# A change to a kernel

A Trainium2 kernel in raw Bass. Each change is traced through the code before it is run; then its result is given, and at the end why.

## The inputs

From the reference program:

~~~python
kernel_name = 'mk_sandwich_d1_jaxref_r4_8cb6d6'
_drawn_inputs = setup_inputs
def setup_inputs(seed: int=0):
    np.random.seed(seed)
    _w = jnp.asarray
    def _L0_attn_setup():
        import jax, jax.numpy as jnp
        import numpy as np
        B, S, H, NH, MRP = (4, 256, 256, 16, 64)
        DK = H // NH
        VOCAB = 2 * MRP + 1
        def _rel_idx(seq_len):
            r = jnp.arange(seq_len)
            dist = r[None, :] - r[:, None]
            return jnp.clip(dist, -MRP, MRP) + MRP
        key = jax.random.key(seed)
        ks = jax.random.split(key, 12)
        sc = 1.0 / np.sqrt(H)
        inp = {'x': jax.random.normal(ks[0], (B, S, H), jnp.float32), 'mask': jnp.ones((B, S), jnp.int32), 'Wq': jax.random.normal(ks[1], (H, H), jnp.float32) * sc, 'bq': jnp.zeros((H,), jnp.float32), 'Wk': jax.random.normal(ks[2], (H, H), jnp.float32) * sc, 'bk': jnp.zeros((H,), jnp.float32), 'Wv': jax.random.normal(ks[3], (H, H), jnp.float32) * sc, 'bv': jnp.zeros((H,), jnp.float32), 'Wo': jax.random.normal(ks[4], (H, H), jnp.float32) * sc, 'bo': jnp.zeros((H,), jnp.float32), 'embK': jax.random.normal(ks[5], (VOCAB, DK), jnp.float32), 'embV': jax.random.normal(ks[6], (VOCAB, DK), jnp.float32)}
        return inp
    _L0_attn_in = _L0_attn_setup()
    def _L0_ffn_setup():
        import jax, jax.numpy as jnp
        import numpy as np
        THRESH_FACTOR = 0.7
        def ternary_quantize(w):
            delta = THRESH_FACTOR * jnp.mean(jnp.abs(w))
            return jnp.where(w > delta, 1.0, jnp.where(w < -delta, -1.0, 0.0)).astype(w.dtype)
        key = jax.random.key(seed)
        k1, k2, k3 = jax.random.split(key, 3)
        B, S, D_IN, D_OUT = (8, 1024, 256, 256)
        inp = {'input': jax.random.normal(k1, (B, S, D_IN), dtype=jnp.float32), 'weight': jax.random.normal(k2, (D_OUT, D_IN), dtype=jnp.float32) * (1.0 / np.sqrt(D_IN)), 'alpha': jnp.ones((1,), dtype=jnp.float32), 'bias': jax.random.normal(k3, (D_OUT,), dtype=jnp.float32) * (1.0 / np.sqrt(D_IN))}
        return inp
    _L0_ffn_in = _L0_ffn_setup()
    _d = {'L0_attn_x': _L0_attn_in['x'], 'L0_attn_mask': _L0_attn_in['mask'], 'L0_attn_Wq': _L0_attn_in['Wq'], 'L0_attn_bq': _L0_attn_in['bq'], 'L0_attn_Wk': _L0_attn_in['Wk'], 'L0_attn_bk': _L0_attn_in['bk'], 'L0_attn_Wv': _L0_attn_in['Wv'], 'L0_attn_bv': _L0_attn_in['bv'], 'L0_attn_Wo': _L0_attn_in['Wo'], 'L0_attn_bo': _L0_attn_in['bo'], 'L0_attn_embK': _L0_attn_in['embK'], 'L0_attn_embV': _L0_attn_in['embV'], 'L0_ffn_weight': _L0_ffn_in['weight'], 'L0_ffn_alpha': _L0_ffn_in['alpha'], 'L0_ffn_bias': _L0_ffn_in['bias']}
    _x0 = _d['L0_attn_x']
    _d['L0_attn_x'] = jax.random.normal(jax.random.fold_in(jax.random.key(seed), 1), (8, 1024, 256), dtype=_x0.dtype)
    del _x0
    return _d
def setup_inputs(seed=0):
    import zlib
    import numpy as np
    out = dict(_drawn_inputs(seed))
    spreads = {'L0_attn_bq': (0.0, 0.1),
     'L0_attn_bk': (0.0, 0.8),
     'L0_attn_bv': (0.0, 0.1),
     'L0_attn_bo': (0.0, 0.1)}
    factors = {'L0_ffn_bias': 8.0}
    for name, (base, spread) in spreads.items():
        noise = np.random.default_rng([zlib.crc32(name.encode()), seed]).standard_normal(out[name].shape)
        drawn = base * np.exp(spread * noise) if base else spread * noise
        out[name] = jnp.asarray(drawn.astype(out[name].dtype))
    for name, factor in factors.items():
        out[name] = (out[name] * factor).astype(out[name].dtype)
    return out
~~~

## The kernel

This version passes the check below. Parts that the changes do not touch are left out, as marked.

~~~python
from contextlib import ExitStack
import numpy as np
import concourse.bass as bass
# ... lines 4 to 9 stand in the diff
P = 128
B, S, H = 8, 1024, 256
NH, D, MRP = 16, 16, 64
VOCAB = 2 * MRP + 1
T = S // P
# ... lines 15 to 22 stand in the diff
ROWS = FAR + 2
QDROWS = SPLIT + 6
CHUNK = 2
NCHUNK = T // CHUNK
CT = CHUNK * P
WIN = 2 * P
HALF = P // 2
FW, GW = P, HALF
PW = FW + GW
SLOT = WIN + HALF
VW = D + 1
QG = 8
NQG = P // QG
EXT = P + WIN - 1
EPS = 1e-5
LOWEST = -3.0e38
QRING, BRING, VRING = 4, 3, 3
class Sem:
    def __init__(self, handle):
        self.handle, self.value = handle, 0
# ... lines 43 to 45 left out
class Queue:
    def __init__(self, done):
        self.items, self.done, self.seen = [], done, {}
    def wait(self, after):
        for sem, value in after:
            if self.seen.get(sem, 0) < value:
                self.seen[sem] = value
                self.items.append(lambda e, s=sem.handle, v=value: e.wait_ge(s, v))
    def do(self, f, after=(), signal=True):
        self.wait(after)
        if signal:
            tok = self.done.up(1)
            self.items.append(lambda e: f(e).then_inc(self.done.handle, 1))
            return tok
        self.items.append(f)
        return None
    def dma(self, out, in_, sem, after=()):
        self.wait(after)
        tok = sem.up(16)
        self.items.append(lambda e: e.dma_start(out, in_).then_inc(sem.handle, 16))
        return tok
# ... lines 67 to 70 left out
    band = [k for k in (t - 1, t, t + 1) if 0 <= k < T]
# ... lines 72 to 75 left out
    first = max(P * t - HALF, 0)
# ... lines 77 to 79 left out
        side = "L" if k < P * t else "C" if k < P * t + P else "R"
# ... lines 81 to 88 left out
def build(nc, a, out):
    ctx = ExitStack()
    with ctx:
        def sb(name, shape, dt=F32):
            return ctx.enter_context(nc.sbuf_tensor(name, shape, dt))
# ... lines 94 to 99 left out
        oacc = ps("oacc", 512)
        misc = [ps(f"misc{i}", 512) for i in range(2)]
        ident = sb("ident", [P, P])
        ones = sb("ones", [P, P])
        wq, wk, wv, wo, wf = (sb(n, [P, 2, H]) for n in ("wq", "wk", "wv", "wo", "wf"))
        bq, bk = sb("bq", [P, G]), sb("bk", [P, G])
        vbase = sb("vbase", [P, 2, H])
        bo, bf = sb("bo", [P, H]), sb("bf", [P, H])
        alpha = sb("alpha", [P, 1])
        relmask, relsum = sb("relmask", [P, QG]), sb("relsum", [P, D])
        headmask, kfar = sb("headmask", [P, HG]), sb("kfar", [P, 2])
        farw = sb("farw", [P, 2, HG])
        partmask = sb("partmask", [SPLIT, 3])
        embk6 = sb("embk6", [SPLIT, VOCAB])
        bandtab = [sb(f"bandtab{i}", [SPLIT, PW], BF16) for i in range(2)]
        reltab = sb("reltab", [P, WIN, D])
# ... lines 116 to 123 stand in the diff
        praw = sb("praw", [P, HG, PW])
        wx = sb("wx", [P, HG, 512])
        wy = sb("wy", [P, 4, 512])
# ... lines 127 to 134 stand in the diff
        attn = sb("attn", [P, T, H])
        xc = sb("xc", [P, CHUNK, H])
        xnT = sb("xnT", [P, 2, CT])
# ... lines 138 to 144 stand in the diff
        ybuf = [sb(f"ybuf{i}", [P, H]) for i in range(2)]
# ... lines 146 to 160 stand in the diff
        POOL = Queue(sem("pool_done"))
        SP = Queue(sem("sp_done"))
        s_const, s_zero, s_x = sem("s_const"), sem("s_zero"), sem("s_x")
        s_chunk = {w: [[sem(f"s_{w}{i}_{c}") for c in range(NCHUNK)] for i in range(2)] for w in ("qd", "far", "kd")}
        s_ks = [[sem(f"s_ks{i}_{c}") for c in range(NCHUNK)] for i in range(2)]
        s_q = [sem(f"s_q{i}") for i in range(QRING)]
        s_nmw, s_nm = [sem(f"s_nmw{i}") for i in range(2)], [sem(f"s_nm{i}") for i in range(2)]
        s_bw, s_br = [sem(f"s_bw{i}") for i in range(2)], [sem(f"s_br{i}") for i in range(BRING)]
        s_xt, s_out = [sem(f"s_xt{i}") for i in range(2)], [sem(f"s_out{i}") for i in range(2)]
        def load(dst, src):
            return SP.dma(dst, src, s_const)
        for t_, n in ((wq, "WqT"), (wk, "WkT"), (wv, "WvT"), (wo, "WoT"), (wf, "WfT")):
            load(t_[:], a[n].rearrange("(i p) o -> p i o", p=P))
        for t_, n in ((ident, "ident"), (bq, "bq"), (bk, "bk"), (relmask, "relmask"), (relsum, "relsum"),
                      (headmask, "headmask"), (kfar, "kfar"), (partmask, "partmask"), (embk6, "embk6")):
            load(t_[:], a[n])
        for t_, n in ((vb_raw, "bv"), (bo[:], "bo"), (bf[:], "bf"), (alpha[:], "alpha")):
            load(t_, a[n].partition_broadcast(P))
        load(vbase[:], a["efarV"].partition_broadcast(P))
        load(relbase[:], a["relbase"].partition_broadcast(P))
        ext = a["extV"]
        consts = load(reltab[:].rearrange("p n d -> p (n d)"), bass.AP(ext.tensor, 0, [[D, P], [1, WIN * D]]))
        ones_set = POOL.do(lambda e: e.memset(ones[:], 1.0))
# ... lines 184 to 207 stand in the diff
                                  [consts])
        for i in range(2):
# ... lines 210 to 216 stand in the diff
                [consts, (DVE.done, DVE.done.value)])
            if c == 0:
                continue
            for part in range(3):
                prev = DVE.do(lambda e, tab=tab: e.tensor_copy(qp[0][0:SPLIT, 0, 0:PW], bt_f[0:SPLIT, 0:PW]), [prev])
                keep = bandtab[tab]
                if part == 0:
                    prev = DVE.do(lambda e, k=keep: e.tensor_scalar(
                        bt_p[0:SPLIT, 0:PW], qp[0][0:SPLIT, 0, 0:PW], partmask[:, 0:1], None, ALU.mult), [prev])
                else:
                    prev = DVE.do(lambda e, i=part: e.scalar_tensor_tensor(
                        bt_p[0:SPLIT, 0:PW], qp[0][0:SPLIT, 0, 0:PW], partmask[:, i:i + 1],
                        bt_p[0:SPLIT, 0:PW], ALU.mult, ALU.add), [prev])
                prev = DVE.do(lambda e: e.tensor_tensor(bt_f[0:SPLIT, 0:PW], bt_f[0:SPLIT, 0:PW],
                                                        qp[0][0:SPLIT, 0, 0:PW], ALU.subtract), [prev])
            tab_ready = DVE.do(lambda e, k=keep: e.tensor_copy(k[:, :], bt_p[0:SPLIT, 0:PW]), [prev])
        prev = DVE.do(lambda e: e.tensor_reduce(small[:, 0:1], wf[:], AX.XY, ALU.add, apply_absolute_value=True), [consts])
        prev = PE.do(lambda e: e.matmul(misc[0][:, 0:1], ones[:], small[:, 0:1], start=True, stop=True),
                     [prev, ones_set])
        prev = DVE.do(lambda e: e.tensor_scalar(small[:, 1:2], misc[0][:, 0:1], 1.0 / (H * H), 0.7, ALU.mult, ALU.mult), [prev])
        prev = DVE.do(lambda e: e.tensor_scalar(small[:, 2:3], small[:, 1:2], -1.0, None, ALU.mult), [prev])
        above, below = zbuf[0], zbuf[1]
        for i in range(2):
            DVE.do(lambda e, i=i: e.tensor_scalar(above[:], wf[:, i, :], small[:, 1:2], None, ALU.is_gt), [prev])
            prev = DVE.do(lambda e, i=i: e.tensor_scalar(below[:], wf[:, i, :], small[:, 2:3], None, ALU.is_lt), [prev])
            prev = DVE.do(lambda e, i=i: e.tensor_tensor(above[:], above[:], below[:], ALU.subtract), [prev])
            wf_ready = prev = DVE.do(lambda e, i=i: e.tensor_scalar(wf[:, i, :], above[:], alpha[:, 0:1], None, ALU.mult), [prev])
        bank = {"n": 0, "free": [wf_ready, v_ones]}
        def small_bank():
            i = bank["n"] % 2
            bank["n"] += 1
# ... lines 248 to 254 stand in the diff
            for i, s_ in enumerate(srcs):
                prev = DVE.do(lambda e, s_=s_, i=i: e.bn_stats(stats[k][:, i, :], s_), after + ln_used[k])
# ... lines 257 to 271 stand in the diff
        xrow = a["x"].rearrange("(b c i p) h -> b c p i h", b=B, c=NCHUNK, i=CHUNK)
        st = {"xc": [], "xnT": [], "qf": [], "qp": [], "fp": [], "qres": []}
        q_loaded, k_loaded, v_written, v_read = {}, {}, {}, {}
        chunk_written = {}
# ... lines 276 to 287 stand in the diff
                        tr = PE.do(lambda e, ih=ih, i=i, m=m: e.matmul(
                            m[:, ih * CT + i * P:ih * CT + (i + 1) * P], xc[:, i, ih * P:(ih + 1) * P], ident[:],
                            start=True, stop=True, is_transpose=True), [loc["xn"], free, consts])
                st["xc"] = [tr]
# ... lines 292 to 298 stand in the diff
                        mm = PE.do(lambda e, g=g, ih=ih, m=m: e.matmul(
# ... lines 300 to 358 stand in the diff
                        ev = DVE.do(lambda e, side=side, ring=ring, g=g, n=n, m=m: e.tensor_tensor(
                            ring[n % VRING][:, c * CHUNK:(c + 1) * CHUNK, :, 0:D].rearrange("p i h d -> p i h d"),
                            m[:, 0:CHUNK * H].rearrange("p (i g h d) -> p g i h d", i=CHUNK, g=G, h=HG)[:, g],
                            vbase[:, side:side + 1, g * P:(g + 1) * P].rearrange("p a (h d) -> p a h d", h=HG)
                            .broadcast_to([P, CHUNK, HG, D]), ALU.add),
# ... lines 364 to 370 stand in the diff
            return [q_loaded[s] for s in range(b * G * T, (b + 1) * G * T)][-QRING:] + \
                   [k_loaded[b * G + g, c] for g in range(G) for c in range(NCHUNK)]
        tok = {}
        def get(*key):
            return [tok[key]] if key in tok else []
        def load_k(n):
            b, g = divmod(n, G)
            for c in range(NCHUNK):
                k_loaded[n, c] = SP.dma(ks[n % 2][0:SPLIT, :, c * CT:(c + 1) * CT], kd[b % 2][g, :, :, c * CT:(c + 1) * CT],
                                        s_ks[n % 2][c], chunk_written[b, c] + [v_ones] + get("st_done", (n - 1) * T - 1))
        def load_q(s):
            n, t = divmod(s, T)
            b, g = divmod(n, G)
# ... lines 384 to 392 stand in the diff
            i = s % QRING
            i_, m, free = small_bank()
            for j in range(2):
                h = 2 * pair + j
                for half in range(2):
                    mm = PE.do(lambda e, h=h, j=j, half=half, m=m: e.matmul(
                        m[HALF * half:HALF * (half + 1), j * PW:(j + 1) * PW],
                        ql[i][0:SPLIT, h, HALF * half:HALF * (half + 1)], bandtab[half][:], start=True, stop=True),
                        [q_loaded[s], tab_ready, free], signal=j == 1)
            ev = ACTQ.do(lambda e, m=m: e.activation(praw[:, 2 * pair:2 * pair + 2, :].rearrange("p h c -> p (h c)"),
                                                     m[:, 0:2 * PW], ACT.Copy), [mm] + get("bw", s - 1))
            freed(i_, ev)
# ... lines 405 to 429 stand in the diff
            i, k, mx = s % QRING, ks[n % 2], maxes[s % 2]
            first = True
            kin = [k_loaded[n, c] for c in range(NCHUNK)] if t == 0 and h == 0 else []
            u = s * HG + h
            for c, key, length, side in score_pieces(t):
                after = [q_loaded[s]] + kin + get("max", u - 1, c // 512)
                last = c + length in (512, S)
                if side == "C":
                    for half, q_ in ((0, qr[i]), (1, ql[i])):
                        r = slice(HALF * half, HALF * (half + 1))
                        mm = PE.do(lambda e, r=r, q_=q_, c=c, key=key, length=length: e.matmul(
                            scores[r, c:c + length], q_[0:FAR, h, r], k[0:FAR, h, key:key + length],
                            start=True, stop=True), after, signal=last and half == 1)
                else:
# ... lines 444 to 448 left out
                    full0 = mm
            width, off = window(t)
            bcol = h * SLOT + off
            mxfree = get("negmax", s - 2)
            DVE.do(lambda e: e.tensor_tensor_reduce(
                junk[u % 2][:, 0:width], scores[:, 0:width], band[s % BRING][:, bcol:bcol + width], 1.0, LOWEST,
                ALU.add, ALU.max, mx[:, h, 0:1]), [full0, tok["br", s]] + mxfree + get("max", u - 1, 1) + [tab_ready])
            tok["max", u, 0] = DVE.do(lambda e: e.tensor_reduce(mx[:, h, 1:2], scores[:, width:512], AX.X, ALU.max))
            tok["max", u, 1] = DVE.do(lambda e: e.tensor_reduce(mx[:, h, 2:3], scores[:, 512:S], AX.X, ALU.max), [mm])
        def max_reduce(s):
            tok["negmax", s] = DVE.do(lambda e: e.tensor_reduce(negmax[s % 2][:], maxes[s % 2][:], AX.X, ALU.max, negate=True),
                                      [tok["max", s * HG + HG - 1, 1]] + get("nmT", s - 2))
        def max_rows(s):
            i_, m, free = small_bank()
# ... lines 463 to 478 stand in the diff
            n, t = divmod(s, T)
            i, k = s % QRING, ks[n % 2]
            tiles = tile_layout(t)[0 if kind == "X" else 1]
            j = bankT["n"] % 3
            bankT["n"] += 1
            m = logitsT[j]
            after = [tok["nm", s], q_loaded[s]] + get("exp", bankT["n"] - 4)
            for c, kt in enumerate(tiles):
                lhs = k[0:ROWS, h, kt * P:(kt + 1) * P]
                band_tile = kind == "X" and abs(kt - t) <= 1
                last = c == len(tiles) - 1
                if kt == t:
                    for half, q_ in ((0, qr[i]), (1, ql[i])):
                        mm = PE.do(lambda e, c=c, half=half, q_=q_, lhs=lhs: e.matmul(
# ... lines 493 to 506 left out
            if kind == "X":
                dst, free = wx[:, h, :], get("rel", s - 1) + get("pvX", s - 1, h // 4)
            else:
                dst = wy[:, h % 4, :]
                free = get("pvY", s - 1, 1) if h < 4 else get("pvY", s, 0)
            e_ = ACTQ.do(lambda e: e.activation(dst, m[:], ACT.Exp), [mm] + free)
            tok["exp", bankT["n"] - 1] = e_
            exp_tok[s, h, kind] = e_
        def weighted(s, blk, kind):
            n, t = divmod(s, T)
            tiles = tile_layout(t)[0 if kind == "X" else 1]
            VL, VR = vl[n % VRING], vr[n % VRING]
            after = [exp_tok[s, 4 * blk + j, kind] for j in range(4)] + v_written[n]
# ... lines 520 to 537 stand in the diff
                tok["pv_all", s] = mm
        def relative(s, part):
            t = s % T
            tiles = tile_layout(t)[0]
            i_, m, free = small_bank()
            after = [exp_tok[s, h, "X"] for h in range(HG)] + [free, reltab_ready]
            for gq in range(NQG // 2):
                q0 = (part * NQG // 2 + gq) * QG
                near = [kt for kt in ((t - 1, t) if q0 < HALF else (t, t + 1)) if 0 <= kt < T]
                for x, kt in enumerate(near):
                    n0 = P * (kt - t) - (q0 + QG - 1) + (EXT // 2)
                    c = tiles.index(kt) * P + q0
                    mm = PE.do(lambda e, n0=n0, c=c, gq=gq, x=x, m=m, near=near: e.matmul(
# ... lines 551 to 591 left out
        otile = out.rearrange("(n p) h -> n p h", p=P)
        last_tile = {}
# ... lines 594 to 605 left out
        def linear(srcT, w, bias, dst, after, dst_free):
            i_, m, free = small_bank()
            for ih in range(2):
                mm = PE.do(lambda e, ih=ih, m=m: e.matmul(m[:, 0:H], srcT[:, ih, :], w[:, ih, :], start=ih == 0, stop=ih == 1),
                           after + [free], signal=ih == 1)
            ev = DVE.do(lambda e, m=m: e.tensor_tensor(dst[:], m[:, 0:H], bias[:], ALU.add), [mm] + dst_free)
            freed(i_, ev)
            return mm, ev
        def tail_attT(b, t):
            r = b * T + t
            tok["att_read", b, t], tok["attT", r] = transposed(attn[:, t, :], attT, [tok["norm", (b * G + 1) * T + t]],
                                                               get("wo", r - 1))
        def tail_wo(b, t):
# ... lines 619 to 631 stand in the diff
            tok["x1tr", r], tok["x1T", r] = transposed(xn1, x1T, [tok["xn1", r]], get("ff", r - 1))
        def tail_ff(b, t):
# ... lines 634 to 655 stand in the diff
            b, g = divmod(n, G)
            z = s * HG
            if t == 0:
                at(z - 18, load_k, n)
            at(z - 24, load_q, s)
            for pair in range(HG // 2):
                at(z - 20 + pair, band_raw, s, pair)
            at(z - 16, band_write, s)
            at(z - 15, band_read, s)
            for h in range(HG):
# ... lines 666 to 671 stand in the diff
                    at(o + j // 2, weights, s, 4 * blk + j, "X")
                at(o + 2, weights, s, 4 * blk, "Y")
                at(o + 2, weights, s, 4 * blk + 1, "Y")
                at(o + 3, weighted, s, blk, "X")
                at(o + 3, weights, s, 4 * blk + 2, "Y")
                at(o + 3, weights, s, 4 * blk + 3, "Y")
                at(o + 5, weighted, s, blk, "Y")
            at(z + 6, relative, s, 0)
            at(z + 7, relative, s, 1)
            at(z + 8, relative_sum, s)
            at(z + 9, out_copy, s)
# ... lines 683 to 698 stand in the diff
                SP.run(e)
            @block.gpsimd
            def _(e):
                POOL.run(e)
            @block.tensor
            def _(e):
                PE.run(e)
            @block.vector
            def _(e):
                DVE.run(e)
            @block.scalar
            def _(e):
                ACTQ.run(e)
# ... lines 712 to 717 left out
    order = np.arange(H).reshape(G, HG, D).transpose(0, 2, 1).reshape(-1)
# ... lines 719 to 748 left out
~~~

## The check

Each version is built for the chip and then run in the instruction-level simulator with its race detector on. The run must end, and the outputs must be finite and agree with the reference within bounds. A version can fail by a data race, a semaphore race, a deadlock, NaN or inf, wrong values, a read of memory that it has not written, or a refusal by the build. The simulator fills memory that was never written with NaN and refuses most reads of bytes that still belong to an earlier tile.

## Change 1, to the kernel above

~~~diff
--- before.py
+++ after.py
@@ -4,6 +4,7 @@
 from concourse import mybir
 F32 = mybir.dt.float32
 BF16 = mybir.dt.bfloat16
+I32 = mybir.dt.int32
 ALU = mybir.AluOpType
 ACT = mybir.ActivationFunctionType
 AX = mybir.AxisListType
@@ -15,8 +16,8 @@
 G = 2
 HG = NH // G
 STEPS = B * G * T
-QPARTS = (0, 1, 2, 0, 1, 0)
-KPARTS = (0, 0, 0, 1, 1, 2)
+QPARTS = (0, 0, 0, 1, 1, 2)
+KPARTS = (1, 0, 2, 0, 1, 0)
 NB = len(QPARTS)
 SPLIT = NB * D
 FAR = SPLIT + 3
@@ -116,8 +117,8 @@
         relbase = sb("relbase", [P, 2, D])
         small = sb("small", [P, 8])
         ks = [sb(f"ks{i}", [ROWS, HG, S], BF16) for i in range(2)]
-        ql = [sb(f"ql{i}", [ROWS, HG, P], BF16) for i in range(QRING)]
-        qr = [sb(f"qr{i}", [ROWS, HG, P], BF16) for i in range(QRING)]
+        qs = [sb(f"qs{i}", [ROWS, 2, HG, P], BF16) for i in range(QRING)]
+        ql, qr = ([q_[:, side] for q_ in qs] for side in range(2))
         vl = [sb(f"vl{i}", [P, T, HG, VW]) for i in range(VRING)]
         vr = [sb(f"vr{i}", [P, T, HG, VW]) for i in range(VRING)]
         band = [sb(f"band{i}", [P, HG * SLOT + HALF]) for i in range(BRING)]
@@ -127,8 +128,7 @@
         junk = [sb(f"junk{i}", [P, WIN], BF16) for i in range(2)]
         maxes = [sb(f"maxes{i}", [P, HG, 3]) for i in range(2)]
         negmax = [sb(f"negmax{i}", [P, HG]) for i in range(2)]
-        nmT = sb("nmT", [HG, P])
-        nm1, nm2 = sb("nm1", [HG, P], BF16), sb("nm2", [HG, P], BF16)
+        nm = sb("nm", [HG, 2, P], BF16)
         relout = sb("relout", [P, 2, 512])
         oT = sb("oT", [P, 2, P])
         rsum = sb("rsum", [P, HG])
@@ -138,7 +138,7 @@
         qf = sb("qf", [P, G, CT])
         qres = sb("qres", [P, G, CT])
         qp = [sb(f"qp{i}", [P, G, CT], BF16) for i in range(3)]
-        fp = [sb(f"fp{i}", [2 * HG, G, CT], BF16) for i in range(3)]
+        fp = sb("fp", [2 * HG, 3, G, CT], BF16)
         attT, x1T = sb("attT", [P, 2, P]), sb("x1T", [P, 2, P])
         vb_raw = attT[:].rearrange("p i t -> p (i t)")
         xt = [sb(f"xt{i}", [P, H]) for i in range(2)]
@@ -146,15 +146,14 @@
         x1 = [sb(f"x1_{i}", [P, H]) for i in range(2)]
         xn1 = sb("xn1", [P, H])
         zbuf = [sb(f"zbuf{i}", [P, H]) for i in range(2)]
-        stats = [sb(f"stats{i}", [P, CHUNK, 6]) for i in range(3)]
-        mv = [sb(f"mv{i}", [P, CHUNK, 2]) for i in range(3)]
-        rs = [sb(f"rs{i}", [P, 5, CHUNK]) for i in range(3)]
+        stats = [sb(f"stats{i}", [P, CHUNK, 6]) for i in range(4)]
+        mv = [sb(f"mv{i}", [P, CHUNK, 2]) for i in range(4)]
+        rs = [sb(f"rs{i}", [P, 4, CHUNK]) for i in range(4)]
         qd = [nc.dram_tensor(f"qd{i}", [G, QDROWS, HG, S], BF16).ap() for i in range(2)]
         kd = [nc.dram_tensor(f"kd{i}", [G, SPLIT, HG, S], BF16).ap() for i in range(2)]
-        FP_, GP_ = 2 * P, P
-        fs = [nc.dram_tensor(f"fs{i}", [HG, P, FP_], F32) for i in range(2)]
-        gs = [nc.dram_tensor(f"gs{i}", [HG, P, GP_], F32) for i in range(2)]
-        nmd = [nc.dram_tensor(f"nmd{i}", [2, HG, P], BF16).ap() for i in range(2)]
+        BROW = HALF + PW + P
+        bs = [nc.dram_tensor(f"bs{i}", [HG, P, BROW], F32) for i in range(2)]
+        nmd = [nc.dram_tensor(f"nmd{i}", [HG, 2, P], BF16) for i in range(2)]
         PE = Queue(sem("pe_done"))
         DVE = Queue(sem("dve_done"))
         ACTQ = Queue(sem("act_done"))
@@ -184,24 +183,20 @@
         cleared = []
         for t_ in band:
             cleared.append(POOL.do(lambda e, t_=t_: e.memset(t_[:], 0.0)))
-        zero_src = band[0][:, 0:FP_]
-        zeroed = []
         for i in range(2):
-            for dst, w in ((fs[i], FP_), (gs[i], GP_)):
-                for h in range(HG):
-                    zeroed.append(SP.dma(dst.ap()[h], zero_src[:, 0:w], s_zero, [cleared[0]]))
-        zeroed = [zeroed[-1]]
+            zeroed = [SP.dma(bs[i].ap().rearrange("h p c -> p h c"),
+                             band[0][:, 0:BROW].rearrange("p (h c) -> p h c", h=1).broadcast_to([P, HG, BROW]),
+                             s_zero, [cleared[0]])]
         for t_ in vl + vr:
             DVE.do(lambda e, t_=t_: e.memset(t_[:, :, :, D:VW], 1.0))
         for t_ in ks:
             DVE.do(lambda e, t_=t_: e.memset(t_[SPLIT:ROWS, :, :], 1.0))
         v_ones = DVE.do(lambda e: e.memset(oacc[:], 0.0))
         reltab_ready = None
-        for i in range(2):
-            hp = P * i
-            reltab_ready = POOL.do(lambda e, i=i, hp=hp: e.tensor_tensor(
-                reltab[:, hp:hp + P, :], reltab[:, hp:hp + P, :],
-                relbase[:, i:i + 1, :].broadcast_to([P, P, D]), ALU.subtract), [consts])
+        for i, (n0, n1) in enumerate(((0, HALF + P), (HALF + P, WIN))):
+            reltab_ready = POOL.do(lambda e, i=i, n0=n0, n1=n1: e.tensor_tensor(
+                reltab[:, n0:n1, :], reltab[:, n0:n1, :],
+                relbase[:, i:i + 1, :].broadcast_to([P, n1 - n0, D]), ALU.subtract), [consts])
         vbase_ready = None
         for i in range(2):
             vbase_ready = POOL.do(lambda e, i=i: e.tensor_tensor(vbase[:, i, :], vbase[:, i, :], vb_raw, ALU.add),
@@ -210,7 +205,7 @@
             farw_ready = DVE.do(lambda e, i=i: e.tensor_scalar(farw[:, i, :], headmask[:], kfar[:, i:i + 1], None,
                                                                ALU.mult), [consts])
         bt_f, bt_p = ybuf[1], ybuf[0]
-        jobs = [(0, 0, FW, 0, VOCAB - 1), (0, FW, GW, 0, 0), (1, 0, FW, 0, 0), (1, FW, GW, HALF, VOCAB - 1)]
+        jobs = [(0, 0, GW, 0, 0), (0, GW, FW, 0, VOCAB - 1), (1, 0, FW, 0, 0), (1, FW, GW, HALF, VOCAB - 1)]
         for tab, c, n, r, base in jobs:
             prev = DVE.do(lambda e, c=c, n=n, r=r, base=base: e.tensor_scalar(
                 bt_f[0:SPLIT, c:c + n], embk6[:, r:r + n], embk6[:, base:base + 1], None, ALU.subtract),
@@ -248,7 +243,7 @@
             return i, misc[i], bank["free"][i]
         def freed(i, tok):
             bank["free"][i] = tok
-        ln_used = [[] for _ in range(3)]
+        ln_used = [[] for _ in range(4)]
         def inv_std(k, srcs, after):
             n = len(srcs)
             r = rs[k]
@@ -257,15 +252,18 @@
             for i in range(n):
                 prev = DVE.do(lambda e, i=i: e.bn_aggr(mv[k][:, i, :], stats[k][:, i, :]), [prev])
             prev = DVE.do(lambda e: e.tensor_scalar(r[:, 0, 0:n], mv[k][:, 0:n, 1], EPS, None, ALU.add), [prev])
-            prev = ACTQ.do(lambda e: e.activation(r[:, 1, 0:n], r[:, 0, 0:n], ACT.Ln), [prev])
-            prev = ACTQ.do(lambda e: e.activation(r[:, 2, 0:n], r[:, 1, 0:n], ACT.Exp, scale=-0.5), [prev])
-            prev = POOL.do(lambda e: e.tensor_tensor(r[:, 3, 0:n], r[:, 0, 0:n], r[:, 2, 0:n], ALU.mult), [prev])
-            prev = POOL.do(lambda e: e.tensor_tensor(r[:, 3, 0:n], r[:, 3, 0:n], r[:, 2, 0:n], ALU.mult), [prev])
-            prev = POOL.do(lambda e: e.tensor_scalar(r[:, 3, 0:n], r[:, 3, 0:n], -0.5, 1.5, ALU.mult, ALU.add), [prev])
-            prev = POOL.do(lambda e: e.tensor_tensor(r[:, 4, 0:n], r[:, 3, 0:n], r[:, 2, 0:n], ALU.mult), [prev])
+            v, h_, y, w_ = (r[:, j, 0:n] for j in range(4))
+            POOL.do(lambda e: e.tensor_scalar(h_, v, -0.5, None, ALU.mult), [prev])
+            prev = POOL.do(lambda e: e.tensor_scalar(y.bitcast(I32), v.bitcast(I32), -0.5, float(0x5f3759df),
+                                                     ALU.mult, ALU.add))
+            for _ in range(3):
+                prev = POOL.do(lambda e: e.tensor_tensor(w_, y, y, ALU.mult), [prev])
+                prev = POOL.do(lambda e: e.tensor_tensor(w_, w_, h_, ALU.mult), [prev])
+                prev = POOL.do(lambda e: e.tensor_scalar(w_, w_, 1.5, None, ALU.add), [prev])
+                prev = POOL.do(lambda e: e.tensor_tensor(y, y, w_, ALU.mult), [prev])
             return prev
         def normed(q, k, i, dst, src, after):
-            tok = q.do(lambda e: e.tensor_scalar(dst, src, mv[k][:, i, 0:1], rs[k][:, 4, i:i + 1],
+            tok = q.do(lambda e: e.tensor_scalar(dst, src, mv[k][:, i, 0:1], rs[k][:, 2, i:i + 1],
                                                  ALU.subtract, ALU.mult), after)
             ln_used[k] = [tok]
             return tok
@@ -276,12 +274,15 @@
         def prep(b, c):
             buf = b % 2
             loc = {}
-            def stage0():
-                got = SP.dma(xc[:], xrow[b, c], s_x, st["xc"])
-                r = inv_std(0, [xc[:, i, :] for i in range(CHUNK)], [got])
+            helper = DVE if b == 0 else POOL
+            def load_x():
+                loc["x"] = SP.dma(xc[:], xrow[b, c], s_x, st["xc"])
+            def normalise():
+                loc["rs"] = inv_std(0, [xc[:, i, :] for i in range(CHUNK)], [loc["x"]])
+            def normalised():
                 for i in range(CHUNK):
-                    loc["xn"] = normed(POOL, 0, i, xc[:, i, :], xc[:, i, :], [r])
-            def stage1():
+                    loc["xn"] = normed(helper, 0, i, xc[:, i, :], xc[:, i, :], [loc["rs"]])
+            def transpose_x():
                 i_, m, free = small_bank()
                 for ih in range(2):
                     for i in range(CHUNK):
@@ -292,7 +293,7 @@
                 loc["xnT"] = ACTQ.do(lambda e, m=m: e.activation(xnT[:].rearrange("p i t -> p (i t)"), m[:, 0:2 * CT],
                                                                 ACT.Copy), [tr] + st["xnT"])
                 freed(i_, loc["xnT"])
-            def project(w, bias, parts, dram, rows, name):
+            def project(w, bias):
                 i_, m, free = small_bank()
                 for g in range(G):
                     for ih in range(2):
@@ -300,59 +301,65 @@
                             m[:, g * CT:(g + 1) * CT], w[:, ih, g * P:(g + 1) * P], xnT[:, ih, :],
                             start=ih == 0, stop=ih == 1), [loc["xnT"], free], signal=ih == 1)
                 for g in range(G):
-                    ev = ACTQ.do(lambda e, g=g, m=m: e.activation(qf[:, g, :], m[:, g * CT:(g + 1) * CT], ACT.Identity,
-                                                                  bias=bias[:, g:g + 1]), [mm] + st["qf"])
+                    for dst, used in ((qf, st["qf"]), (qp[0], st["qp"])):
+                        ev = ACTQ.do(lambda e, g=g, m=m, dst=dst: e.activation(
+                            dst[:, g, :], m[:, g * CT:(g + 1) * CT], ACT.Identity, bias=bias[:, g:g + 1]), [mm] + used)
                 freed(i_, ev)
-                src, after = qf, [ev] + st["qp"]
+                prev = helper.do(lambda e: e.tensor_tensor(qres[:], qf[:], qp[0][:], ALU.subtract), [ev] + st["qres"])
+                st["qf"] = [prev]
+                prev = helper.do(lambda e: e.tensor_copy(qp[1][:], qres[:]), [prev] + st["qp"])
+                prev = helper.do(lambda e: e.tensor_tensor(qp[2][:], qres[:], qp[1][:], ALU.subtract), [prev])
+                st["qres"] = [prev]
+                loc["split"] = prev
+                return ev
+            def write(parts, dram, rows, name):
+                s_ = s_chunk[name][buf][c]
                 for k in range(3):
-                    cp = POOL.do(lambda e, src=src, k=k: e.tensor_copy(qp[k][:], src[:]), after)
-                    if k < 2:
-                        sub = POOL.do(lambda e, src=src, k=k: e.tensor_tensor(qres[:], src[:], qp[k][:], ALU.subtract),
-                                      [cp] + st["qres"])
-                        src, after = qres, [sub]
-                st["qf"], st["qres"] = [sub], [cp]
-                s_ = s_chunk[name][buf][c]
-                old = chunk_reads(b - 2)
-                for r, k in enumerate(parts):
-                    w_ = POOL.dma(bass.AP(dram[buf].tensor, r * D * HG * S + c * CT,
-                                          [[S, P], [rows * HG * S, G], [1, CT]]), qp[k][:], s_, [cp] + old)
+                    at_ = [r for r in range(NB) if parts[r] == k]
+                    step = at_[1] - at_[0] if len(at_) > 1 else 1
+                    for g in range(G):
+                        w_ = SP.dma(bass.AP(dram[buf].tensor, (g * rows + at_[0] * D) * HG * S + c * CT,
+                                            [[S, P], [step * D * HG * S, len(at_)], [1, CT]]),
+                                    qp[k][:, g:g + 1, :].broadcast_to([P, len(at_), CT]), s_,
+                                    [loc["split"]] + chunk_reads(b - 2))
                 st["qp"] = [w_]
                 chunk_written.setdefault((b, c), []).append(w_)
-                return ev
-            def stage2():
-                loc["q"] = project(wq, bq, QPARTS, qd, QDROWS, "qd")
-            def stage2b():
+            def project_q():
+                loc["q"] = project(wq, bq)
+            def write_q():
+                write(QPARTS, qd, QDROWS, "qd")
+            def far_rows():
                 i_, m, free = small_bank()
                 mm = PE.do(lambda e, m=m: e.matmul(m[0:2 * HG, 0:G * CT], farw[:].rearrange("p a h -> p (a h)"),
                                                    qf[:].rearrange("p g t -> p (g t)"), start=True, stop=True),
                            [loc["q"], farw_ready, free])
                 st["qf"] = st["qf"] + [mm]
                 fv = qres[0:2 * HG, :, :]
-                ev = DVE.do(lambda e, m=m: e.tensor_copy(fv.rearrange("p g t -> p (g t)"), m[0:2 * HG, 0:G * CT]),
-                            [mm] + st["qres"])
+                mv_ = m[0:2 * HG, 0:G * CT].rearrange("p (g t) -> p g t", g=G)
+                cp = DVE.do(lambda e: e.tensor_copy(fp[:, 0], mv_), [mm] + st["fp"])
+                ev = DVE.do(lambda e: e.tensor_tensor(fv, mv_, fp[:, 0], ALU.subtract), [cp] + st["qres"])
                 freed(i_, ev)
-                prev = ev
-                for k in range(3):
-                    cp = POOL.do(lambda e, k=k: e.tensor_copy(fp[k][:], fv), [prev] + st["fp"])
-                    if k < 2:
-                        prev = POOL.do(lambda e, k=k: e.tensor_tensor(fv, fv, fp[k][:], ALU.subtract), [cp])
-                st["qres"] = [cp]
-                s_ = s_chunk["far"][buf][c]
-                for k in range(3):
-                    w_ = POOL.dma(bass.AP(qd[buf].tensor, (SPLIT + 2 * k) * HG * S + c * CT,
-                                          [[S, 2 * HG], [QDROWS * HG * S, G], [1, CT]]), fp[k][:], s_, [cp])
+                cp = helper.do(lambda e: e.tensor_copy(fp[:, 1], fv), [ev])
+                loc["far"] = helper.do(lambda e: e.tensor_tensor(fp[:, 2], fv, fp[:, 1], ALU.subtract), [cp])
+                st["qres"] = [loc["far"]]
+            def write_far():
+                for g in range(G):
+                    w_ = SP.dma(bass.AP(qd[buf].tensor, (g * QDROWS + SPLIT) * HG * S + c * CT,
+                                        [[S, 2 * HG], [2 * HG * S, 3], [1, CT]]), fp[:, :, g, :],
+                                s_chunk["far"][buf][c], [loc["far"]] + chunk_reads(b - 2))
                 st["fp"] = [w_]
                 chunk_written[b, c].append(w_)
-            def stage3():
-                project(wk, bk, KPARTS, kd, SPLIT, "kd")
-            def stage4():
+            def project_k():
+                project(wk, bk)
+            def write_k():
+                write(KPARTS, kd, SPLIT, "kd")
+            def project_v():
                 i_, m, free = small_bank()
                 for i in range(CHUNK):
                     for ih in range(2):
                         mm = PE.do(lambda e, i=i, ih=ih, m=m: e.matmul(
                             m[:, i * H:(i + 1) * H], xnT[:, ih, i * P:(i + 1) * P], wv[:, ih, :],
                             start=ih == 0, stop=ih == 1), [loc["xnT"], free], signal=ih == 1)
-                st["xnT"] = [mm]
                 for side, ring in enumerate((vl, vr)):
                     for g in range(G):
                         n = b * G + g
@@ -364,7 +371,10 @@
                             [mm, vbase_ready] + v_read.get(n - VRING, []))
                         v_written[n] = [ev]
                 freed(i_, ev)
-            return [stage0, stage1, stage2, stage2b, stage3, stage4]
+            def xnT_free():
+                st["xnT"] = [(PE.done, PE.done.value)]
+            return [(-9, load_x), (-7, normalise), (-4, normalised), (0, transpose_x), (1, project_q), (2, project_v),
+                    (3, far_rows), (4, write_q), (4, project_k), (4, xnT_free), (5, write_far), (7, write_k)]
         def chunk_reads(b):
             if b < 0:
                 return []
@@ -384,9 +394,9 @@
             i = s % QRING
             after = chunk_written[b, t // CHUNK] + get("st_done", s - QRING)
             src = qd[b % 2][g]
-            for side, q_ in enumerate((ql[i], qr[i])):
-                SP.dma(q_[0:SPLIT, :, :], src[0:SPLIT, :, t * P:(t + 1) * P], s_q[i], after)
-                q_loaded[s] = SP.dma(q_[SPLIT:FAR, :, :],
+            for side in range(2):
+                SP.dma(qs[i][0:SPLIT, side], src[0:SPLIT, :, t * P:(t + 1) * P], s_q[i], after)
+                q_loaded[s] = SP.dma(qs[i][SPLIT:FAR, side],
                                      bass.AP(src.tensor, src.offset + (SPLIT + side) * HG * S + t * P,
                                              [[2 * HG * S, 3], [S, HG], [1, P]]), s_q[i], after)
         def band_raw(s, pair):
@@ -405,25 +415,19 @@
             tok["praw", s] = ev
         def band_write(s):
             k = s % 2
-            for half in range(2):
+            for half, c0 in ((0, HALF), (1, P)):
                 rows = slice(HALF * half, HALF * (half + 1))
-                f0, g0 = (0, HALF) if half == 0 else (P, 0)
-                after = [tok["praw", s]] + zeroed + get("br", s - 2)
-                SP.dma(fs[k].ap()[:, rows, f0:f0 + FW].rearrange("h p c -> p h c"), praw[rows, :, 0:FW], s_bw[k], after)
-                tok["bw", s] = SP.dma(gs[k].ap()[:, rows, g0:g0 + GW].rearrange("h p c -> p h c"),
-                                      praw[rows, :, FW:PW], s_bw[k], after)
+                tok["bw", s] = SP.dma(bs[k].ap()[:, rows, c0:c0 + PW].rearrange("h p c -> p h c"), praw[rows, :, :],
+                                      s_bw[k], [tok["praw", s]] + zeroed + get("br", s - 2))
         def band_read(s):
             k, i = s % 2, s % BRING
             slots = band[i][:, 0:HG * SLOT].rearrange("p (h c) -> p h c", h=HG)
             after = [tok["bw", s], cleared[-1]] + get("st_done", s - BRING)
-            for half in range(2):
+            for half, c0, o, w in ((0, HALF, HALF, HALF), (0, HALF + P, P, WIN - HALF),
+                                   (1, HALF, HALF, WIN - HALF), (1, HALF + WIN, WIN, HALF)):
                 rows = slice(HALF * half, HALF * (half + 1))
-                flo, glo = (HALF + HALF, HALF) if half == 0 else (HALF, HALF + WIN - HALF)
-                SP.dma(slots[rows, :, flo:flo + WIN - HALF],
-                       bass.AP(fs[k], HALF * half * FP_ + HALF, [[FP_ - 1, HALF], [P * FP_, HG], [1, WIN - HALF]]),
-                       s_br[i], after)
-                tok["br", s] = SP.dma(slots[rows, :, glo:glo + HALF],
-                                      bass.AP(gs[k], HALF * half * GP_ + HALF, [[GP_ - 1, HALF], [P * GP_, HG], [1, HALF]]),
+                tok["br", s] = SP.dma(slots[rows, :, o:o + w],
+                                      bass.AP(bs[k], HALF * half * BROW + c0, [[BROW - 1, HALF], [P * BROW, HG], [1, w]]),
                                       s_br[i], after)
         def row_max(s, h):
             n, t = divmod(s, T)
@@ -463,16 +467,16 @@
             tr = PE.do(lambda e, m=m: e.matmul(m[0:HG, 0:P], negmax[s % 2][:], ident[:], start=True, stop=True,
                                                is_transpose=True), [tok["negmax", s], free])
             tok["nmT", s] = tr
-            ev = DVE.do(lambda e, m=m: e.tensor_copy(nmT[:], m[0:HG, 0:P]), [tr] + get("nm2", s - 1))
-            freed(i_, ev)
-            c1 = POOL.do(lambda e: e.tensor_copy(nm1[:], nmT[:]), [ev] + get("nmw", s - 1))
-            c2 = tok["nm2", s] = POOL.do(lambda e: e.tensor_tensor(nm2[:], nmT[:], nm1[:], ALU.subtract), [c1])
-            k, i = s % 2, s % QRING
-            after = [c2] + get("nm", s - 2)
-            POOL.dma(nmd[k][0], nm1[:], s_nmw[k], after)
-            w_ = tok["nmw", s] = POOL.dma(nmd[k][1], nm2[:], s_nmw[k], after)
-            for q_ in (ql[i], qr[i]):
-                tok["nm", s] = POOL.dma(q_[FAR:ROWS, :, :], nmd[k], s_nm[k], [w_] + get("st_done", s - QRING))
+            c1 = DVE.do(lambda e, m=m: e.tensor_copy(nm[:, 0], m[0:HG, 0:P]), [tr] + get("nmw", s - 1))
+            tok["nm2", s] = DVE.do(lambda e, m=m: e.tensor_tensor(nm[:, 1], m[0:HG, 0:P], nm[:, 0], ALU.subtract), [c1])
+            freed(i_, tok["nm2", s])
+        def max_write(s):
+            tok["nmw", s] = SP.dma(nmd[s % 2].ap(), nm[:], s_nmw[s % 2], [tok["nm2", s]] + get("nm", s - 2))
+        def max_read(s):
+            for side in range(2):
+                tok["nm", s] = SP.dma(qs[s % QRING][FAR:ROWS, side],
+                                      bass.AP(nmd[s % 2], 0, [[P, 2], [2 * P, HG], [1, P]]), s_nm[s % 2],
+                                      [tok["nmw", s]] + get("st_done", s - QRING))
         bankT = {"n": 0}
         exp_tok = {}
         def weights(s, h, kind):
@@ -520,18 +524,14 @@
             if blk == 0 and kind == "X":
                 after = after + get("o_out", s - 1)
             for c, kt in enumerate(tiles):
-                for half in ((0, 1) if kt == t else (None,)):
-                    for j in range(4):
-                        h = 4 * blk + j
-                        V = VL if kt < t or half == 1 else VR
-                        q0, qn = (0, P) if half is None else (HALF * half, HALF)
-                        src = wx[:, h, :] if kind == "X" else wy[:, j, :]
-                        start = blk == 0 and kind == "X" and c == 0 and half in (None, 0)
-                        last = c == len(tiles) - 1 and half in (None, 1) and j == 3
-                        mm = PE.do(lambda e, V=V, h=h, j=j, c=c, q0=q0, qn=qn, kt=kt, src=src, start=start: e.matmul(
-                            oacc[32 * j:32 * j + VW, blk * P + q0:blk * P + q0 + qn], V[:, kt, h, :],
-                            src[:, c * P + q0:c * P + q0 + qn], start=start, stop=True, skip_group_check=True),
-                            after, signal=last)
+                for j in range(4):
+                    h = 4 * blk + j
+                    V = VL if kt <= t else VR
+                    src = wx[:, h, :] if kind == "X" else wy[:, j, :]
+                    mm = PE.do(lambda e, V=V, h=h, j=j, c=c, kt=kt, src=src: e.matmul(
+                        oacc[32 * j:32 * j + VW, blk * P:(blk + 1) * P], V[:, kt, h, :], src[:, c * P:(c + 1) * P],
+                        start=blk == 0 and kind == "X" and c == 0, stop=True, skip_group_check=True),
+                        after, signal=c == len(tiles) - 1 and j == 3)
             tok["pv" + kind, s, blk] = mm
             if kind == "Y" and blk == 1:
                 v_read[n] = [mm]
@@ -619,13 +619,19 @@
             r = b * T + t
             y = ybuf[r % 2]
             tok["wo", r], ev = linear(attT, wo, bo, y, [tok["attT", r]], get("x1", r - 2))
-            iv = inv_std(1, [y[:]], [ev])
-            yn = normed(DVE, 1, 0, y[:], y[:], [iv])
+            tok["iy", r] = inv_std(1, [y[:]], [ev])
+        def tail_x1(b, t):
+            r = b * T + t
+            y = ybuf[r % 2]
+            yn = normed(DVE, 1, 0, y[:], y[:], [tok["iy", r]])
             tok["x1", r] = POOL.do(lambda e: e.tensor_tensor(x1[r % 2][:], y[:], xt[r % 2][:], ALU.add),
                                    [yn, tok["xt", r]] + get("z", r - 2))
         def tail_norm(b, t):
             r = b * T + t
-            iv = inv_std(2, [x1[r % 2][:]], [tok["x1", r]])
+            tok["ix", r] = inv_std(2, [x1[r % 2][:]], [tok["x1", r]])
+        def tail_normed(b, t):
+            r = b * T + t
+            iv = tok["ix", r]
             tok["xn1", r] = normed(DVE, 2, 0, xn1[:], x1[r % 2][:], [iv] + get("x1tr", r - 1))
         def tail_x1T(b, t):
             r = b * T + t
@@ -634,22 +640,24 @@
             r = b * T + t
             z = zbuf[r % 2]
             tok["ff", r], ev = linear(x1T, wf, bf, z, [tok["x1T", r], wf_ready], get("stored", r - 2))
-            iv = inv_std(1, [z[:]], [ev])
-            zn = normed(DVE, 1, 0, z[:], z[:], [iv])
+            tok["iz", r] = inv_std(3, [z[:]], [ev])
+        def tail_out(b, t):
+            r = b * T + t
+            z = zbuf[r % 2]
+            zn = normed(DVE, 3, 0, z[:], z[:], [tok["iz", r]])
             tok["z", r] = POOL.do(lambda e: e.tensor_tensor(z[:], z[:], x1[r % 2][:], ALU.add), [zn])
-            last_tile[r % 2] = tok["stored", r] = POOL.dma(otile[r], z[:], s_out[r % 2], [tok["z", r]])
+        def tail_store(b, t):
+            r = b * T + t
+            last_tile[r % 2] = tok["stored", r] = SP.dma(otile[r], zbuf[r % 2][:], s_out[r % 2], [tok["z", r]])
         PE.wait([consts])
         ACTQ.wait([consts, vbase_ready])
-        for c in range(NCHUNK):
-            for stage in prep(0, c):
-                stage()
         todo = {}
         def at(slot, f, *args):
             todo.setdefault(slot, []).append((f, args))
-        for b in range(1, B):
+        for b in range(B):
             for c in range(NCHUNK):
-                first = ((b - 1) * G * T + T + c) * HG + 12
-                for x, stage in enumerate(prep(b, c)):
+                first = ((b - 1) * G * T + T + c) * HG + 12 if b else 8 * c - 60
+                for x, stage in prep(b, c):
                     at(first + x, stage)
         for s in range(STEPS):
             n, t = divmod(s, T)
@@ -666,6 +674,8 @@
                 at(z - 12 + h, row_max, s, h)
             at(z - 5, max_reduce, s)
             at(z - 4, max_rows, s)
+            at(z - 3, max_write, s)
+            at(z - 2, max_read, s)
             for blk in range(2):
                 o = z + 4 * blk
                 for j in range(4):
@@ -683,16 +693,14 @@
             at(z + 10, out_norm, s)
             if g == 1:
                 o = z + 11 if b == B - 1 else z + 11 + T * HG - HG
-                at(o - 3, tail_load, b, t)
-                at(o, tail_attT, b, t)
-                at(o + 1, tail_wo, b, t)
-                at(o + 4, tail_norm, b, t)
-                at(o + 6, tail_x1T, b, t)
-                at(o + 7, tail_ff, b, t)
+                for x, f in enumerate((tail_load, None, None, tail_attT, tail_wo, None, tail_x1, tail_norm, None, tail_normed,
+                                       tail_x1T, tail_ff, None, tail_out, tail_store)):
+                    if f:
+                        at(o - 3 + x, f, b, t)
         for slot in sorted(todo):
             for f, args in todo[slot]:
                 f(*args)
-        POOL.wait([last_tile[0], last_tile[1]])
+        SP.wait([last_tile[0], last_tile[1]])
         with nc.Block() as block:
             @block.sync
             def _(e):
~~~

### Trace

1. The hunks, in order.
- `I32` added. `QPARTS` and `KPARTS` permuted.
- `ql`/`qr` become views of `qs[i]` [ROWS,2,HG,P]. `nmT`, `nm1`, `nm2` become `nm`. `fp` becomes one tensor. `stats`/`mv`/`rs` get four sets, and `rs` four rows.
- `fs`/`gs` become `bs`, BROW = 64+192+128 = 384. `nmd` becomes [HG,2,P].
- Zeroing takes one DMA per `bs`. The `reltab` base split moves from 128 to 192. The half-0 band table is reordered.
- `inv_std` becomes a Newton iteration on Pool.
- `prep` is cut into twelve stages with explicit slots, batch 0 included. Its DRAM writes move to SP.
- `load_q`, `band_write`, `band_read` and `max_rows` are rewritten; `max_write` and `max_read` are new.
- `weighted` loses its half split. The tail gets more stages, and its store moves to SP.

2. Part pairs. By row they are (0,1),(0,0),(0,2),(1,1),(1,0),(2,0), the same six products as before. In `write`, `QPARTS` gives at_ = [0,1,2],[3,4],[5]; `KPARTS` gives [1,3,5] step 2, [0,4] step 4, [2]. Every group has one constant step, so the AP addresses the intended rows. The host lines that fill `partmask` and `embk6` are left out, so no finding rests on them.

3. Band scratch, half 0. The write puts G at columns 64..127 and F at 128..255. Row p reads column 64-p+j into slot 64+j, which is G index j-p, with zeros below column 64. The second read takes 192-p+j into slot 128+j, F index 64+j-p, at most column 383. Half 1 has F at 128..255 and G at 256..319; its reads 64-p+j and 320-p+j give F index j-64-p and G index 64+j-p. All stay inside 384 columns and match the tables in `jobs`. The two zeroing DMAs bring `s_zero` to 32 and the later wait is for 32, so both have landed.

4. Does the merged diagonal tile in `weighted` use the wrong V for queries 0..63? It now takes VL for `kt <= t`. In `relative`, n = 191-q for kt = t, so n runs 64..191; kt = t-1 uses 0..63 and kt = t+1 uses 192..255. The new `(0, HALF + P)` range subtracts the left base from 0..191, which is what VL requires over the whole diagonal tile. Both query halves include kt = t in `near`. The base change cancels.

5. PSUM flags there: start only for blk 0, X, c 0, once per quadrant 32*j. Block 1 writes columns 128..255 with clear bits and overwrites, as the Trainium skill's PSUM page describes for disjoint columns after one `first_mm`. This closes.

6. Row maxima. `max_rows` at z-4 waits `get("nmw", s - 1)`, recorded at z-11. `max_write` at z-3 waits `get("nm", s - 2)`, recorded at z-18. `max_read` at z-2 waits `st_done` of s-4 by its `get`, and `weights` starts at z. The DRAM AP [[P,2],[2P,HG],[1,P]] matches [HG,2,P]. DVE reads one PSUM operand per instruction. No stale key appears.

7. Newton. y = y(1.5 - 0.5 v y²), with the result in row 2, which `normed` reads. The `h_` op carries no wait of its own before the seed op, but the loop waits the later Pool count, which needs both increments. Rounding the int32 seed through fp32 loses only low bits. `ln_used[1]` is set at o+3 and next read at o+9; set 2 at o+6 against o+12; set 3 at o+10 against o+16.

8. Can SP deadlock now that it carries everything? Every wait names a token already returned in trace order, and each queue runs in trace order, so no cycle can form. The danger is the reverse: a `get` or `st[...]` read before its producer is traced.

9. That question applied to `st["xc"]`. `load_x` runs `SP.dma(xc[:], xrow[b, c], s_x, st["xc"])` when its slot is processed. The list is renewed only in `transpose_x`, by `st["xc"] = [tr]`. The slots are `(-9, load_x), (-7, normalise), (-4, normalised), (0, transpose_x)`. For batch 0, first = 8c-60:
- c = 0: load -69, normalise -67, normalised -64, transpose -60.
- c = 1: load -61, normalise -59, normalised -56, transpose -52.
- c = 2: load -53, transpose -44.
Slots run in sorted order, so chunk 1's load at -61 is traced before chunk 0's transpose at -60. `st["xc"]` is still the initial `[]`.

10. Does another line hold that DMA back? `xc` is still one buffer, `sb("xc", [P, CHUNK, H])`. Between -69 and -61 SP gets no other batch-0 operation: the first `write_q` is at -56 and `load_q` starts at -24. The SP waits in front are from setup and name none of chunk 0's operations. So SP issues chunk 0's and chunk 1's loads back to back into the same bytes. The Trainium skill's DMA page says two DMAs are unordered even on one engine or queue, and that only the completion semaphore orders them. Write against write is unordered. So is chunk 1's write against chunk 0's `bn_stats`, in-place `normed` and four transposes.

11. Middle and last trips. Chunk 2's load at -53 sees only chunk 0's transpose, not chunk 1's at -52; chunk 3's load at -45 misses chunk 2's at -44. For b = 1, first is 76, 84, 92, 100: the load for c = 1 is at 75, before the transpose at 76. The fault repeats for every chunk after the first of each batch.

12. Secondary effect: DVE waits `s_x` for 16 for chunk 0 while chunk 1's DMA may also be adding to `s_x`, so both could supply counts. DVE meets that wait only after its setup operations, which include waits for the constants; the two overlapping writes of `xc` go out from SP earlier.

13. Other pipeline state. `st["xnT"]` is renewed at +4 after `project_k`, before the next transpose at +8. `st["qp"]` is renewed by `write_q` in slot +4, ahead of `project_k` in that slot's list, and by `write_k` at +7 before `project_q` at +9. `st["fp"]` is renewed at +5, before +11. Batch 1's last `write_k` is at 107, before its `load_k` at 110. These close.

14. Weighing: the one-slot overlap of `load_x` with the previous `transpose_x` leaves writes and reads of `xc` unordered on every schedule. The ambiguous `s_x` count and possible wrong values follow from it and are met later. The forecast is a data race on `xc`, first between the loads of chunks 0 and 1.

Verdict before the run: it fails with a data race (chance of passing: 4 in 100).

### Result

The version failed with a data race.

~~~text
RaceCondition: Single-core race (core 0)
WRITE(xc) without proper synchronization with prior op WRITE(xc) that updates s_x to 16, but this WRITE only waited on s_x >= 0. Both are SDMA packets (numbered per (queue, engine) ring, over the whole run, in the order their producers registered them): prior is packets on HWDGE queue of SP (qSPDynamicHW) engines 0,1,2,3,4,5,6,7,8,9,10,11,12,13,14,15 (#23 on engine 0); current is packets on HWDGE queue of SP (qSPDynamicHW) engines 0,1,2,3,4,5,6,7,8,9,10,11,12,13,14,15 (#24 on engine 0): same ring (engine 0), but no packet from #23 up to (not including) #24 carries DMB or WB, and a bit on the l [cut]
Prior Instruction I-76 :  SP DMACopy out=[dt.float32@xc_set:[[512, 128], [256, 2], [1, 256]]] in=[dt.float32@in_x_set:[[256, 128], [32768, 2], [1, 256]]] queue=qSPDynamicHW mode=Copy oob_is_err=True cce_op=AluOpType.bypass single_packet=False ant_dge_precooked=True  update:S[s_x]+=16
Current Instruction I-77 :  SP DMACopy out=[dt.float32@xc_set:[[512, 128], [256, 2], [1, 256]]] in=[dt.float32@in_x_set+65536:[[256, 128], [32768, 2], [1, 256]]] queue=qSPDynamicHW mode=Copy oob_is_err=True cce_op=AluOpType.bypass single_packet=False ant_dge_precooked=True  update:S[s_x]+=16
~~~

## Trying a fix

Steps 9 to 11 found it: I-76 and I-77 are the loads of chunks 0 and 1 into `xc`, packets #23 and #24, the second with `s_x >= 0` because `st["xc"]` is still empty. With one `xc` buffer a repair must trace each load after the previous `transpose_x`; moving its slot keeps one buffer. The message is cut after "a bit on the l".

~~~diff
--- before.py
+++ after.py
@@ -374,5 +374,5 @@
             def xnT_free():
                 st["xnT"] = [(PE.done, PE.done.value)]
-            return [(-9, load_x), (-7, normalise), (-4, normalised), (0, transpose_x), (1, project_q), (2, project_v),
+            return [(-8, load_x), (-7, normalise), (-4, normalised), (0, transpose_x), (1, project_q), (2, project_v),
                     (3, far_rows), (4, write_q), (4, project_k), (4, xnT_free), (5, write_far), (7, write_k)]
         def chunk_reads(b):
~~~

Chunks are eight slots apart, so a load at -8 shares the previous transpose's slot. `at` appended that chunk's stages first, so `st["xc"]` already holds its last transpose, which in turn follows the `s_x` wait and all uses of `xc`. The load still precedes `normalise`. No count or memory size changes. The remaining risk is a later fault that the early stop hid, such as in the rewritten scratch transfers or the integer seed; the printed waits and address ranges there appear sound. Chance of passing: 84 in 100.

The patched version passed the check.

The run confirms the cure: each later load of `xc` waits for the preceding chunk's last transpose; the patched version was not run on a chip. It gives up one slot of lead before `normalise`. "Chunks are eight slots apart" holds only within a batch: chunk 3 of batch 0 has its `transpose_x` at -36 and batch 1's first load is at 68, so no slot is shared there and the load is traced well after that transpose. The other hunks passed together, none tested alone.

## Why change 1 failed

The rule is from the Trainium skill's DMA page: the same queue or engine does not order two DMAs, only a completion semaphore does.

Tracing order protected these lines before the change: batch 0 ran all stages of a chunk in turn, and later batches had `stage1` one slot after `stage0`, inside the 8-slot spacing. A chip would be exposed too (not run): nothing keeps chunk 1's rows from replacing chunk 0's before these are normalised or transposed.

The trace in hindsight. The forecast before the change's run was right. Step 9 decided it, and step 10 found the pair of loads.

Step 2 is false in "(1,1),(1,0)": by row, `QPARTS` and `KPARTS` give (1,0) and then (1,1); the set of six products is still unchanged. Step 7 is false in "The `h_` op carries no wait of its own": it waits `[prev]`, and the seed op is the one given no wait.

Step 12's ambiguous `s_x` count is absent from the patched version, where the next load waits for a transpose that follows the use of the earlier count. The patched version's pass leaves the doubts that the trace closed without a failure in the simulator. Step 2 left the host lines open.

To carry over. When stages of a software pipeline that share one buffer get new slots, compare the distance from the refill to the stage that records the last read with the spacing between iterations: if it exceeds the spacing, the refill captures a stale token or none. If it equals the spacing, the order within the slot decides.
